# A change to a kernel

A Trainium2 kernel in raw Bass. Each change is traced through the code before it is run; then its result is given, and at the end why.

## The inputs

From the reference program:

~~~python
kernel_name = 'mk_seq_postln_d1_jaxref_r8_fe7d10'
~~~

The reference program's inputs, by name, type and shape:

~~~text
L0_attn_x: float32 [2, 1024, 128]
L0_attn_W_in: float32 [128, 512]
L0_attn_conv_w: float32 [256, 1, 4]
L0_attn_conv_b: float32 [256]
L0_attn_W_x: float32 [256, 32]
L0_attn_W_dt: float32 [256, 256]
L0_attn_b_dt: float32 [256]
L0_attn_A_log: float32 [16]
L0_attn_D: float32 [256]
L0_attn_W_out: float32 [256, 128]
L0_ffn_w_g: float32 [128, 8]
L0_ffn_c_fc: float32 [8, 128, 512]
L0_ffn_c_proj: float32 [8, 512, 128]
~~~

## The kernel

This version passes the check below. Parts that the changes do not touch are left out, as marked.

~~~python
from contextlib import ExitStack
import numpy as np
import concourse.bass as bass
from concourse import mybir
from concourse.alu_op_type import AluOpType as ALU
F32 = mybir.dt.float32
BF16 = mybir.dt.bfloat16
U32 = mybir.dt.uint32
ACT = mybir.ActivationFunctionType
AX = mybir.AxisListType
P = 128
BATCH, SEQ, D_MODEL = 2, 1024, 128
D_INNER, D_STATE, D_CONV = 256, 16, 4
TOKENS = BATCH * SEQ
DT = D_INNER // P
CH = 512
NCH = SEQ // CH
NQ = TOKENS // CH
TILES = TOKENS // P
TPC = CH // P
PAD = D_CONV - 1
N_EXP, TOP_K, D_HID = 8, 2, 512
HT = D_HID // P
NEG_INF = -1000000000.0
CAPACITY = int(TOP_K * 1.25 * TOKENS / N_EXP)
CAPACITY += CAPACITY % 2
SLOT_TILES = CAPACITY // P
assert SLOT_TILES * P == CAPACITY
SLOTS = N_EXP * CAPACITY
ROW = D_MODEL + 2
ROW_TO, ROW_WEIGHT = D_MODEL, D_MODEL + 1
RESULTS = TOP_K * TOKENS
NOWHERE = 4 * RESULTS
CLEARS = 8
PAIRS = N_EXP // 2
HALF = CAPACITY // 2
RUNS = TOP_K * TILES
EPS = 1e-05
UNITS = NCH * DT
class Tally:
    def __init__(self):
        self.n = 0
    def up(self, k=1):
        self.n += k
        return self.n
def layer_program(nc, x, W_in, channel_values, W_x, W_dt, A_log, W_out, w_g, c_fc, c_proj, out):
    with ExitStack() as ctx:
        def sb(name, shape, dt=F32):
            return ctx.enter_context(nc.sbuf_tensor(name, shape, dt))
        def sem(name):
            return ctx.enter_context(nc.semaphore(name))
        slot_rows = nc.dram_tensor("slot_rows", [SLOTS, ROW], F32, kind="Internal").ap()
        result_rows = nc.dram_tensor("result_rows", [RESULTS, D_MODEL], F32, kind="Internal").ap()
# ... lines 54 to 64 left out
        w_g_sb = sb("w_g_sb", [P, N_EXP])
# ... lines 66 to 68 left out
        selector = sb("selector", [P, 2 * D_STATE, P], BF16)
        upto = sb("upto", [P, P], BF16)
        ones = sb("ones", [P, P], BF16)
        blank = sb("blank", [P, SLOTS // P // CLEARS, ROW])
        zeros = sb("zeros", [P, RESULTS // P // CLEARS * D_MODEL])
        x_tok = sb("x_tok", [P, TILES, D_MODEL])
        x_chan = sb("x_chan", [P, TOKENS])
# ... lines 76 to 89 left out
        x1 = sent[:, 0, :, 0:D_MODEL]
        final = x_tok
        stats = sb("stats", [P, TILES, 6])
        moments = sb("moments", [P, TILES, 2])
        log_var = sb("log_var", [P, TILES])
        rstd = sb("rstd", [P, TILES])
        newton = sb("newton", [P, TILES])
        expert_number = sb("expert_number", [P, N_EXP])
        logits = sb("logits", [P, TILES, N_EXP])
        sorted_logits = sb("sorted_logits", [P, TILES, N_EXP])
        sorted_experts = sb("sorted_experts", [P, TILES, N_EXP], U32)
        expert = sb("expert", [P, TOP_K, TILES])
        chosen = sb("chosen", [P, BATCH, TOP_K, TILES // BATCH, N_EXP], BF16)
# ... lines 103 to 123 left out
        x1_chan = x_chan
# ... lines 125 to 129 left out
        psum = ctx.enter_context(nc.psum_tensor("psum", [P, 8, CH], F32))
        Y_BANK, A_BANK, B_BANK, C_BANK = 0, 4, 6, 7
        BC_BANK = [B_BANK, C_BANK, B_BANK, Y_BANK + 3]
        DT_BANK = [A_BANK, A_BANK, A_BANK, Y_BANK + 1]
# ... lines 134 to 162 left out
        dve_step = sem("dve_step")
        act_step = sem("act_step")
        gp_step = sem("gp_step")
# ... lines 166 to 174 left out
        gated = sem("gated")
        out_projected = sem("out_projected")
        residual_ready = sem("residual_ready")
        moments_ready = sem("moments_ready")
        rstd_ready = sem("rstd_ready")
        x1_ready = sem("x1_ready")
        x1_turned = sem("x1_turned")
        x1_chan_ready = sem("x1_chan_ready")
        logits_ready = sem("logits_ready")
# ... lines 184 to 186 left out
        ranks_counted = sem("ranks_counted")
        logits_copied = sem("logits_copied")
        ranks_taken = sem("ranks_taken")
# ... lines 190 to 215 left out
        LAST = BATCH * D_STATE - 1
        GROUPS = TILES // TPC
        HALF_TILES = TILES // BATCH
        COUNTS = TOP_K * HALF_TILES * N_EXP
# ... lines 220 to 233 left out
            def load_first(g, i):
                sp.dma_start(fc_sb[:, i, :], c_fc[bass.ds(2 * g + i, 1), :, :].rearrange("e p m -> p (e m)")).then_inc(fc_loaded[i], 16)
            def load_second(g, i):
                sp.dma_start(proj_sb[:, i, :, :],
                             c_proj[bass.ds(2 * g + i, 1), :, :].rearrange("e (h p) m -> p (e h) m", p=P)).then_inc(proj_loaded[i], 16)
            def load_rows(g, i):
                sp.dma_start(rows_in[:, i, :, :],
                             slot_rows[bass.ds((2 * g + i) * CAPACITY, CAPACITY), :].rearrange("(s p) d -> p s d", p=P)).then_inc(rows_loaded[i], 16)
# ... lines 242 to 269 left out
        def _(pe):
            pe.wait_ge(ident_made, 2)
            def turn_x(q):
                pe.wait_ge(x_loaded[q], 16)
                if q:
                    pe.wait_ge(x_chan_ready, q)
                for j in range(TPC):
                    last = nc.tensor.transpose(psum[:, C_BANK, j * P:(j + 1) * P], x_tok[:, TPC * q + j, :], ident[:, :])
                last.then_inc(x_turned, 1)
            def project_in(q):
                pe.wait_ge(x_chan_ready, q + 1)
                for r in range(2 * DT):
                    if q and r < DT:
                        pe.wait_ge(x_in_ready, DT * (q - 1) + r + 1)
                    elif q:
                        pe.wait_ge(z_ready, DT * (q - 1) + r - DT + 1)
                    nc.tensor.matmul(psum[:, Y_BANK + r, :], w_in_sb[:, r * P:(r + 1) * P], x_chan[:, q * CH:(q + 1) * CH],
                                     start=True, stop=True).then_inc(in_projected, 1)
            def project_bc(q):
                for k in range(DT):
                    last = nc.tensor.matmul(psum[:, BC_BANK[q], :], w_x4[:, k, :, :].rearrange("p a b -> p (a b)"),
                                            u[:, k, q * CH:(q + 1) * CH], start=(k == 0), stop=(k == DT - 1))
                last.then_inc(bc_projected, 1)
            def project_dt(q, r):
                for k in range(DT):
                    last = nc.tensor.matmul(psum[:, DT_BANK[q] + r, :], w_dt_sb[:, k, r * P:(r + 1) * P],
                                            u[:, k, q * CH:(q + 1) * CH], start=(k == 0), stop=(k == DT - 1))
                last.then_inc(dt_projected, 1)
# ... lines 298 to 323 left out
            def spread_b(i, b, c):
                n = i - D_STATE * b
                first = isinstance(i, int) and i == 0
                parts = bc_parts[:, b * SEQ + c * CH:b * SEQ + (c + 1) * CH]
                if not (first and c == 0):
                    pe.wait_ge(drive_ready, UNITS * i + DT * c)
                nc.tensor.matmul(psum[:, B_BANK, :], selector[:, bass.ds(n, 1), :].rearrange("p a b -> p (a b)"), parts,
                                 start=True, stop=True).then_inc(b_spread, 1)
            def spread_c(i, b, c):
                n = i - D_STATE * b
                first = isinstance(i, int) and i == 0
                parts = bc_parts[:, b * SEQ + c * CH:b * SEQ + (c + 1) * CH]
                if not (first and c == 0):
                    pe.wait_ge(c_ready, NCH * i + c)
                nc.tensor.matmul(psum[:, C_BANK, :], selector[:, bass.ds(n + D_STATE, 1), :].rearrange("p a b -> p (a b)"), parts,
                                 start=True, stop=True).then_inc(c_spread, 1)
            def add_to_y(i, c):
                for d in range(DT):
                    pe.wait_ge(product_ready, UNITS * i + DT * c + d + 1)
                    nc.tensor.matmul(psum[:, Y_BANK + DT * c + d, :], ident[:, :], product[:, c, d, :],
                                     start=False, stop=True, skip_group_check=True).then_inc(summed, 1)
            def start_y(b, c, channels=range(DT)):
                for d in channels:
                    t = b * SEQ + c * CH
                    nc.tensor.matmul(psum[:, Y_BANK + DT * c + d, :], diag_d[:, d, :], u[:, d, t:t + CH],
                                     start=True, stop=True, skip_group_check=True)
            def states(i, b):
                spread_b(i, b, 0)
                add_to_y(i - 2, 1)
                spread_c(i, b, 0)
                spread_b(i, b, 1)
                add_to_y(i - 1, 0)
                spread_c(i, b, 1)
# ... lines 357 to 396 left out
            OUT_BANKS = [B_BANK, C_BANK, Y_BANK, Y_BANK + 1]
            pe.wait_ge(w_late_loaded, 32)
            def project_out(g):
                pe.wait_ge(gated, DT * (g + 1))
                for j in range(TPC):
                    for k in range(DT):
                        t = (TPC * g + j) * P
                        last = nc.tensor.matmul(psum[:, OUT_BANKS[g], j * P:(j + 1) * P], z_gate[:, k, t:t + P], w_out_sb[:, k, :],
                                                start=(k == 0), stop=(k == DT - 1))
                last.then_inc(out_projected, 1)
            def turn_x1(g):
                pe.wait_ge(x1_ready, TPC * (g + 1))
                for j in range(TPC):
                    last = nc.tensor.transpose(psum[:, A_BANK + g % 2, j * P:(j + 1) * P], x1[:, TPC * g + j, :], ident[:, :])
                last.then_inc(x1_turned, 1)
            def make_logits(b):
                for g in range(NCH * b, NCH * (b + 1)):
                    pe.wait_ge(x1_chan_ready, g + 1)
                    for j in range(TPC * g, TPC * (g + 1)):
                        last = nc.tensor.matmul(psum[:, Y_BANK + 2, j * N_EXP:(j + 1) * N_EXP], x1_chan[:, j * P:(j + 1) * P], w_g_sb[:, :],
                                                start=True, stop=True)
                last.then_inc(logits_ready, 1)
            def count_choices(b):
                marks = chosen[:, b, :, :, :].rearrange("p k j e -> p (k j e)")
                at = slice(b * COUNTS, (b + 1) * COUNTS)
                pe.wait_ge(chosen_ready, b + 1)
                nc.tensor.matmul(psum[:, Y_BANK + 3, at], upto[:, :], marks, start=True, stop=True)
                nc.tensor.matmul(psum[:, A_BANK, at], ones[:, :], marks, start=True, stop=True).then_inc(ranks_counted, 1)
            pe.wait_ge(drive_ready, UNITS * (LAST + 1))
            project_out(0)
            pe.wait_ge(c_ready, NCH * (LAST + 1))
            project_out(1)
            for c in range(NCH):
                add_to_y(LAST, c)
            pe.wait_ge(scanned, UNITS * (LAST + 1))
            project_out(2)
            turn_x1(0)
            turn_x1(1)
            project_out(3)
            pe.wait_ge(gated, BATCH * UNITS)
            make_logits(0)
            pe.wait_ge(logits_copied, 1)
            count_choices(0)
            pe.wait_ge(ranks_taken, 1)
            turn_x1(2)
            turn_x1(3)
            make_logits(1)
            pe.wait_ge(x1_chan_ready, GROUPS)
            pe.wait_ge(logits_copied, 2)
            count_choices(1)
            def turn_rows(g, i):
                e = 2 * g + i
                pe.wait_ge(rows_loaded[i], 16 * (g + 1))
                if not (isinstance(e, int) and e == 0):
                    pe.wait_ge(rows_chan_ready, e)
                for s in range(SLOT_TILES):
                    last = nc.tensor.transpose(psum[:, s // TPC, (s % TPC) * P:(s % TPC + 1) * P], rows_in[:, i, s, 0:D_MODEL], ident[:, :])
                last.then_inc(rows_turned, 1)
            def first_layer(g, i):
                e = 2 * g + i
                first = isinstance(e, int) and e == 0
                pe.wait_ge(fc_loaded[i], 16 * (g + 1))
                pe.wait_ge(rows_chan_ready, e + 1)
                for h in range(HT):
                    if not (first and h < 2):
                        pe.wait_ge(hidden_ready, HT * e + h - 1)
                    for s in range(2):
                        last = nc.tensor.matmul(psum[:, 2 + 2 * (h % 2) + s, 0:HALF], fc_sb[:, i, h * P:(h + 1) * P],
                                                rows_chan[:, i, s * HALF:(s + 1) * HALF], start=True, stop=True)
                    last.then_inc(fc_done, 1)
            def second_layer(g, i):
                e = 2 * g + i
                pe.wait_ge(proj_loaded[i], 16 * (g + 1))
                pe.wait_ge(hidden_ready, HT * (e + 1))
                if not (isinstance(e, int) and e == 0):
                    pe.wait_ge(rows_out_ready, e)
                for s in range(SLOT_TILES):
                    for h in range(HT):
                        last = nc.tensor.matmul(psum[:, 6 + s // TPC, (s % TPC) * P:(s % TPC + 1) * P], hidden[i][:, h, s * P:(s + 1) * P],
                                                proj_sb[:, i, h, :], start=(h == 0), stop=(h == HT - 1))
                last.then_inc(proj_done, 1)
# ... lines 478 to 481 left out
            def expert_pair(g):
                first_layer(g, 1)
                turn_rows(g + 1, 0)
                second_layer(g, 0)
                first_layer(g + 1, 0)
                turn_rows(g + 1, 1)
                second_layer(g, 1)
# ... lines 489 to 495 left out
        def _(act):
# ... lines 497 to 501 left out
            def activate_u(q):
                for d in range(DT):
                    act.wait_ge(conv_done, DT * q + d + 1)
                    part = u[:, d, q * CH:(q + 1) * CH]
                    nc.scalar.activation(part, part, ACT.Silu).then_inc(u_ready, 1)
            def add_dt_bias(q):
                for d in range(DT):
                    act.wait_ge(dt_projected, DT * q + d + 1)
                    nc.scalar.activation(dt[:, d, q * CH:(q + 1) * CH], psum[:, DT_BANK[q] + d, :], ACT.Identity,
                                         bias=b_dt_sb[:, d:d + 1]).then_inc(dt_raw_ready, 1)
# ... lines 512 to 515 left out
            def copy_x_in(q):
                b, c = divmod(q, NCH)
                for d in range(DT):
                    act.wait_ge(in_projected, 2 * DT * q + d + 1)
                    nc.scalar.activation(x_in[:, d, b, PAD + c * CH:PAD + (c + 1) * CH], psum[:, Y_BANK + d, :],
                                         ACT.Copy).then_inc(x_in_ready, 1)
            def activate_z(q):
                for d in range(DT):
                    act.wait_ge(in_projected, 2 * DT * q + DT + d + 1)
                    nc.scalar.activation(z_gate[:, d, q * CH:(q + 1) * CH], psum[:, Y_BANK + DT + d, :],
                                         ACT.Silu).then_inc(z_ready, 1)
# ... lines 527 to 611 left out
            for c in range(NCH):
                for d in range(DT):
                    act.wait_ge(summed, UNITS * (D_STATE - 1) + DT * c + d + 1)
                    nc.scalar.activation(y_first[:, c, d, :], psum[:, Y_BANK + DT * c + d, :], ACT.Copy).then_inc(y_first_ready, 1)
                decays(D_STATE + 1, 1, [c])
            with act.Fori(D_STATE + 2, 2 * D_STATE) as i:
                decays(i, 1)
            def inverse_root(tiles, ready, value, done):
                act.wait_ge(ready, value)
                nc.scalar.activation(log_var[:, tiles], moments[:, tiles, 1], ACT.Ln, scale=-2.0).then_inc(act_step, 1)
                act.wait_ge(act_step, step.up())
                nc.scalar.activation(rstd[:, tiles], log_var[:, tiles], ACT.Exp, scale=-0.5).then_inc(done, 1)
            for b in range(BATCH):
                half = slice(HALF_TILES * b, HALF_TILES * (b + 1))
                inverse_root(half, moments_ready, b + 1, rstd_ready)
                for g in range(NCH * b, NCH * (b + 1)):
                    act.wait_ge(x1_turned, g + 1)
                    nc.scalar.activation(x1_chan[:, g * CH:(g + 1) * CH], psum[:, A_BANK + g % 2, :], ACT.Copy).then_inc(x1_chan_ready, 1)
                    tiles = slice(TPC * g, TPC * (g + 1))
                    nc.scalar.activation(sent[:, 1, tiles, 0:D_MODEL], sent[:, 0, tiles, 0:D_MODEL], ACT.Copy).then_inc(sent_copied, 1)
                act.wait_ge(above_ready, 2 * (b + 1))
                nc.scalar.activation(exps[:, :, half], above[:, :, half], ACT.Exp).then_inc(exps_ready, 1)
            act.preload_act_table(ACT.Gelu)
            def activate_hidden(g, i):
                e = 2 * g + i
                first = isinstance(g, int) and g == 0
                if not first:
                    act.wait_ge(proj_done, e - 1)
                for h in range(HT):
                    act.wait_ge(fc_done, HT * e + h + 1)
                    nc.scalar.activation(hidden[i][:, h, :].rearrange("p (s k) -> p s k", s=2),
                                         psum[:, 2 + 2 * (h % 2):4 + 2 * (h % 2), 0:HALF], ACT.Gelu).then_inc(hidden_ready, 1)
# ... lines 644 to 652 left out
        def _(gp):
# ... lines 654 to 656 left out
            nc.gpsimd.affine_select(out=ident[:, :], in_=ident[:, :], compare_op=ALU.not_equal, fill=1.0, base=0,
                                    pattern=[[-1, P]], channel_multiplier=1).then_inc(ident_made, 1)
            nc.gpsimd.memset(pick[:, :], 0.0).then_inc(gp_step, 1)
            for base in (0, 64, 96):
                gp.wait_ge(gp_step, step.up())
                nc.gpsimd.affine_select(out=pick[:, :], in_=pick[:, :], compare_op=ALU.not_equal, fill=1.0, base=-base,
                                        pattern=[[-1, 2 * D_STATE]], channel_multiplier=1).then_inc(pick_made if base == 96 else gp_step, 1)
            nc.gpsimd.memset(upto[:, :], 1.0).then_inc(gp_step, 1)
            gp.wait_ge(gp_step, step.up())
            nc.gpsimd.affine_select(out=upto[:, :], in_=upto[:, :], compare_op=ALU.is_ge, fill=0.0, base=0,
                                    pattern=[[1, P]], channel_multiplier=-1).then_inc(gp_step, 1)
            nc.gpsimd.memset(ones[:, :], 1.0).then_inc(gp_step, 1)
            nc.gpsimd.iota(expert_number[:, :], pattern=[[1, N_EXP]], base=0, channel_multiplier=0,
                           allow_small_or_imprecise_dtypes=True).then_inc(gp_step, 1)
            nc.gpsimd.memset(run_totals[:, :, :, :], 0.0).then_inc(gp_step, 1)
            nc.gpsimd.memset(run_keep[:, :, :, :], 1.0).then_inc(gp_step, 1)
            gp.wait_ge(gp_step, step.up(5))
            nc.gpsimd.memset(run_keep[:, :, :, 0:1], 0.0).then_inc(consts_made, 1)
            nc.gpsimd.memset(blank[:, :, :], 0.0).then_inc(gp_step, 1)
            gp.wait_ge(gp_step, step.up())
            nc.gpsimd.memset(blank[:, :, ROW_TO:ROW_TO + 1], float(NOWHERE)).then_inc(blanks_made, 1)
            nc.gpsimd.memset(zeros[:, :], 0.0).then_inc(blanks_made, 1)
            nc.gpsimd.iota(sent[:, :, :, ROW_TO], pattern=[[TOKENS, TOP_K], [P, TILES]], base=0, channel_multiplier=1,
                           allow_small_or_imprecise_dtypes=True).then_inc(sent_tagged, 1)
            gp.wait_ge(vectors_loaded, 16 * 2)
            for d in range(DT):
                nc.gpsimd.tensor_tensor(diag_d[:, d, :], ident[:, :], d_sb[:, d:d + 1].to_broadcast([P, P]), ALU.mult).then_inc(diag_ready, 1)
            def times_u(q):
                for d in range(DT):
                    gp.wait_ge(dt_ready, DT * q + d + 1)
                    at = slice(q * CH, (q + 1) * CH)
                    nc.gpsimd.tensor_tensor(dtu[:, d, at], dt[:, d, at], u[:, d, at], ALU.mult).then_inc(dtu_ready, 1)
            for q in range(NCH):
                times_u(q)
            def products(i):
                first = isinstance(i, int) and i == 0
                for c in range(NCH):
                    gp.wait_ge(c_ready, NCH * i + c + 1)
                    gp.wait_ge(scanned, UNITS * i + DT * (c + 1))
                    if not first:
                        gp.wait_ge(summed, UNITS * (i - 1) + DT * (c + 1))
                    nc.gpsimd.tensor_tensor(product[:, c, :, :], state[:, c, :, :],
                                            c_wide[:, c, :].unsqueeze(1).to_broadcast([P, DT, CH]), ALU.mult).then_inc(product_ready, DT)
            products(0)
            products(1)
            times_u(NCH)
            with gp.Fori(2, BATCH * D_STATE) as i:
                products(i)
            gp.wait_ge(rows_cleared, 16 * 2 * CLEARS)
            gp.wait_ge(sent_tagged, 1)
            def scatter(k, j):
                gp.indirect_dma_start(out=slot_rows, out_offset=bass.IndirectOffsetOnAxis(ap=scatter_at[:, k, j:j + 1], axis=0),
                                      in_=sent[:, k, j, :], in_offset=None, bounds_check=SLOTS - 1,
                                      oob_is_err=False).then_inc(scattered, 16)
            gp.wait_ge(slots_ready, 2)
            gp.wait_ge(sent_copied, NCH)
            for j in range(HALF_TILES):
                scatter(1, j)
            gp.wait_ge(scattered, 16 * HALF_TILES)
            for j in range(HALF_TILES):
                scatter(0, j)
            gp.wait_ge(slots_ready, 4)
            gp.wait_ge(sent_copied, GROUPS)
            for k in range(TOP_K):
                for j in range(HALF_TILES, TILES):
                    scatter(k, j)
            for g in range(PAIRS):
                for i in range(2):
                    gp.wait_ge(rows_out_ready, 2 * g + i + 1)
                    for s in range(SLOT_TILES):
                        gp.indirect_dma_start(out=result_rows, out_offset=bass.IndirectOffsetOnAxis(ap=result_at[:, i, s:s + 1], axis=0),
# ... lines 728 to 730 left out
        def _(dve):
# ... lines 732 to 734 left out
            def copy_x(q):
                dve.wait_ge(x_turned, q + 1)
                nc.vector.tensor_copy(x_chan[:, q * CH:(q + 1) * CH], psum[:, C_BANK, :]).then_inc(x_chan_ready, 1)
# ... lines 738 to 750 left out
            def take_scan_inputs(q):
                at = slice(q * CH, (q + 1) * CH)
                dve.wait_ge(bc_projected, q + 1)
                nc.vector.tensor_copy(bc_parts[:, at], psum[:, BC_BANK[q], :]).then_inc(dve_step, 1)
                high_done = step.up()
                dve.wait_ge(dve_step, high_done)
                nc.vector.tensor_tensor(bc_rest[64:, :], psum[64:, BC_BANK[q], :], bc_parts[64:, at], ALU.subtract).then_inc(dve_step, 1)
                rest_done = step.up()
                dve.wait_ge(dve_step, rest_done)
                nc.vector.tensor_copy(bc_parts[64:, at], bc_rest[64:, :]).then_inc(dve_step, 1)
                dve.wait_ge(dve_step, step.up())
                nc.vector.tensor_tensor(bc_parts[96:, at], bc_rest[96:, :], bc_parts[96:, at], ALU.subtract).then_inc(bc_taken, 1)
# ... lines 763 to 776 left out
            def finish_dt(q, d):
                dve.wait_ge(soft_ready, DT * q + d + 1)
                part = dt[:, d, q * CH:(q + 1) * CH]
                nc.vector.scalar_tensor_tensor(part, part, 0.0, soft[:, q % 2, d, :], ALU.max, ALU.add).then_inc(dt_ready, 1)
# ... lines 781 to 783 left out
            def drives(i, b, c):
                t = b * SEQ + c * CH
                if isinstance(i, int) and i == 0:
                    dve.wait_ge(dtu_ready, DT * (c + 1))
                dve.wait_ge(b_spread, NCH * i + c + 1)
                if not (isinstance(i, int) and i == 0):
                    dve.wait_ge(scanned, UNITS * (i - 1) + DT * (c + 1))
                nc.vector.tensor_tensor(drive[:, c, :, :], dtu[:, :, t:t + CH],
                                        psum[:, B_BANK, :].unsqueeze(1).to_broadcast([P, DT, CH]), ALU.mult).then_inc(drive_ready, DT)
            def scan_channels(i, c, d):
                unit = UNITS * i + DT * c + d
                dve.wait_ge(decay_ready, unit + 1)
                dve.wait_ge(drive_ready, unit + 1)
                if not (isinstance(i, int) and i == 0):
                    dve.wait_ge(product_ready, unit - UNITS + 1)
                if c:
                    dve.wait_ge(scanned, unit - DT + 1)
                before = state[:, c - 1, d, CH - 1:CH] if c else 0.0
                nc.vector.tensor_tensor_scan(state[:, c, d, :], psum[:, A_BANK + d, :], drive[:, c, d, :], before,
                                             ALU.mult, ALU.add).then_inc(scanned, 1)
            def scans(i, b, next_b):
                scan_channels(i, 0, 0)
                drives(i, b, 1)
                scan_channels(i, 0, 1)
                scan_channels(i, 1, 0)
                if next_b is not None:
                    drives(i + 1, next_b, 0)
                scan_channels(i, 1, 1)
            def gate(b, c):
                t = b * SEQ + c * CH
                for d in range(DT):
                    if b == 0:
                        dve.wait_ge(y_first_ready, DT * c + d + 1)
                        y = y_first[:, c, d, :]
                    else:
                        dve.wait_ge(summed, UNITS * LAST + DT * c + d + 1)
                        y = psum[:, Y_BANK + DT * c + d, :]
                    part = z_gate[:, d, t:t + CH]
                    nc.vector.tensor_tensor(part, part, y, ALU.mult).then_inc(gated, 1)
# ... lines 823 to 841 left out
            def take_moments(rows, g):
                tiles = slice(TPC * g, TPC * (g + 1))
                for j in range(TPC * g, TPC * (g + 1)):
                    nc.vector.bn_stats(stats[:, j, :], rows[:, j, :]).then_inc(dve_step, 1)
                first = step.up(TPC) - TPC
                for j in range(TPC):
                    dve.wait_ge(dve_step, first + j + 1)
                    nc.vector.bn_aggr(moments[:, TPC * g + j, :], stats[:, TPC * g + j, :]).then_inc(dve_step, 1)
                dve.wait_ge(dve_step, step.up(TPC))
                return nc.vector.tensor_scalar(moments[:, tiles, 1], moments[:, tiles, 1], EPS, -0.5, ALU.add, ALU.mult)
            def refine(tiles, ready, value):
                dve.wait_ge(ready, value)
                nc.vector.tensor_tensor(newton[:, tiles], rstd[:, tiles], rstd[:, tiles], ALU.mult).then_inc(dve_step, 1)
                dve.wait_ge(dve_step, step.up())
                nc.vector.tensor_tensor(newton[:, tiles], newton[:, tiles], moments[:, tiles, 1], ALU.mult).then_inc(dve_step, 1)
                dve.wait_ge(dve_step, step.up())
                nc.vector.scalar_tensor_tensor(rstd[:, tiles], newton[:, tiles], 1.5, rstd[:, tiles], ALU.add, ALU.mult).then_inc(dve_step, 1)
                dve.wait_ge(dve_step, step.up())
            def normalize(rows, g, done):
                for j in range(TPC * g, TPC * (g + 1)):
                    nc.vector.tensor_scalar(rows[:, j, :], rows[:, j, :], moments[:, j, 0:1], rstd[:, j:j + 1],
                                            ALU.subtract, ALU.mult).then_inc(done, 1)
            def first_norm_moments(g):
                tiles = slice(TPC * g, TPC * (g + 1))
                bank = [B_BANK, C_BANK, Y_BANK, Y_BANK + 1][g]
                dve.wait_ge(out_projected, g + 1)
                nc.vector.tensor_tensor(x1[:, tiles, :], x_tok[:, tiles, :],
                                        psum[:, bank, :].rearrange("p (j d) -> p j d", d=D_MODEL), ALU.add).then_inc(residual_ready, 1)
                dve.wait_ge(residual_ready, g + 1)
                take_moments(x1, g).then_inc(moments_ready if g % NCH else dve_step, 1)
                if g % NCH == 0:
                    dve.wait_ge(dve_step, step.up())
            def first_norm(b):
                refine(slice(HALF_TILES * b, HALF_TILES * (b + 1)), rstd_ready, b + 1)
                for g in range(NCH * b, NCH * (b + 1)):
                    normalize(x1, g, x1_ready)
            def chain(ins):
                ins.then_inc(dve_step, 1)
                dve.wait_ge(dve_step, step.up())
            shape = [P, TOP_K, HALF_TILES, N_EXP]
            def choose(b):
                half = slice(HALF_TILES * b, HALF_TILES * (b + 1))
                dve.wait_ge(logits_ready, b + 1)
                nc.vector.tensor_copy(logits[:, half, :],
                                      psum[:, Y_BANK + 2, HALF_TILES * N_EXP * b:HALF_TILES * N_EXP * (b + 1)].rearrange(
                                          "p (j e) -> p j e", e=N_EXP)).then_inc(logits_copied, 1)
                dve.wait_ge(logits_copied, b + 1)
                for j in range(HALF_TILES * b, HALF_TILES * (b + 1)):
                    nc.vector.max(sorted_logits[:, j, :], logits[:, j, :]).then_inc(dve_step, 1)
                first = step.up(HALF_TILES) - HALF_TILES
                for j in range(HALF_TILES):
                    at = HALF_TILES * b + j
                    dve.wait_ge(dve_step, first + j + 1)
                    nc.vector.max_index(sorted_experts[:, at, :], sorted_logits[:, at, :], logits[:, at, :]).then_inc(dve_step, 1)
                dve.wait_ge(dve_step, step.up(HALF_TILES))
                top = sorted_logits[:, half, 0:TOP_K].rearrange("p j k -> p k j")
                chain(nc.vector.tensor_copy(expert[:, :, half], sorted_experts[:, half, 0:TOP_K].rearrange("p j k -> p k j")))
                dve.wait_ge(consts_made, 1)
                nc.vector.tensor_tensor(chosen[:, b, :, :, :], expert[:, :, half].unsqueeze(3).to_broadcast(shape),
                                        expert_number[:, :].unsqueeze(1).unsqueeze(1).to_broadcast(shape), ALU.is_equal).then_inc(chosen_ready, 1)
                chain(nc.vector.tensor_scalar(peak[:, half], top[:, 0, :], NEG_INF, None, ALU.max))
                nc.vector.tensor_scalar(above[:, TOP_K, half], peak[:, half], -1.0, NEG_INF, ALU.mult, ALU.add).then_inc(above_ready, 1)
                nc.vector.tensor_tensor(above[:, 0:TOP_K, half], top, peak[:, half].unsqueeze(1).to_broadcast([P, TOP_K, HALF_TILES]),
                                        ALU.subtract).then_inc(above_ready, 1)
                for k, offset in enumerate((-1, CAPACITY)):
                    nc.vector.tensor_scalar(slot_base[:, k, half], expert[:, k, half], float(CAPACITY), float(4 * SLOTS + offset),
                                            ALU.mult, ALU.add).then_inc(dve_step, 1)
                    step.up()
                dve.wait_ge(exps_ready, b + 1)
                chain(nc.vector.tensor_tensor(denom[:, half], exps[:, 0, half], exps[:, 1, half], ALU.add))
                chain(nc.vector.scalar_tensor_tensor(denom[:, half], exps[:, TOP_K, half], float(N_EXP - TOP_K), denom[:, half], ALU.mult, ALU.add))
                chain(nc.vector.reciprocal(denom[:, half], denom[:, half]))
                chain(nc.vector.tensor_tensor(weight[:, :, half], exps[:, 0:TOP_K, half],
                                              denom[:, half].unsqueeze(1).to_broadcast([P, TOP_K, HALF_TILES]), ALU.mult))
            def place(b):
                half = slice(HALF_TILES * b, HALF_TILES * (b + 1))
                dve.wait_ge(ranks_counted, b + 1)
                at = slice(b * COUNTS, (b + 1) * COUNTS)
                chain(nc.vector.tensor_copy(run_totals[:, :, :, HALF_TILES * b + 1:HALF_TILES * (b + 1) + 1],
                                            psum[:, A_BANK, at].rearrange("p (k j e) -> p e k j", k=TOP_K, e=N_EXP)))
                flat = lambda a: a[:, :, :, :].rearrange("p a b c -> p (a b c)")
                chain(nc.vector.tensor_tensor_scan(flat(run_before), flat(run_keep), flat(run_totals), 0.0, ALU.mult, ALU.add))
                nc.vector.tensor_tensor(ranks[:, :, :, :], run_before[:, :, :, half].rearrange("p e k j -> p k j e"),
                                        psum[:, Y_BANK + 3, at].rearrange("p (k j e) -> p k j e", k=TOP_K, e=N_EXP), ALU.add).then_inc(ranks_taken, 1)
                dve.wait_ge(ranks_taken, b + 1)
                if b:
                    nc.vector.tensor_tensor(firsts[:, :, :], chosen[:, b, 1, :, :],
                                            run_before[:, :, 0, TILES].unsqueeze(1).to_broadcast(shape[:1] + shape[2:]), ALU.mult).then_inc(dve_step, 1)
                    step.up()
                chain(nc.vector.tensor_tensor(ranks[:, :, :, :], ranks[:, :, :, :], chosen[:, b, :, :, :], ALU.mult))
                if b:
                    nc.vector.tensor_reduce(first_count[:, :], firsts[:, :, :], axis=AX.X, op=ALU.add).then_inc(dve_step, 1)
                    step.up()
                chain(nc.vector.tensor_reduce(rank[:, :, half], ranks[:, :, :, :], axis=AX.X, op=ALU.add))
                if b:
                    nc.vector.tensor_tensor(first_count[:, :], first_count[:, :], rank[:, 1, half], ALU.add).then_inc(dve_step, 1)
                    step.up()
                nc.vector.tensor_tensor(slot_base[:, 0, half], slot_base[:, 0, half], rank[:, 0, half], ALU.add).then_inc(dve_step, 1)
                step.up()
                chain(nc.vector.tensor_tensor(slot_base[:, 1, half], slot_base[:, 1, half], rank[:, 1, half], ALU.subtract))
                if b:
                    nc.vector.tensor_scalar(kept[:, 0, half], rank[:, 0, half], float(CAPACITY), None, ALU.is_le).then_inc(dve_step, 1)
                    step.up()
                    chain(nc.vector.tensor_scalar(kept[:, 1, half], first_count[:, :], float(CAPACITY), None, ALU.is_le))
                else:
                    chain(nc.vector.tensor_scalar(kept[:, :, half], rank[:, :, half], float(CAPACITY), None, ALU.is_le))
                nc.vector.tensor_tensor(sent[:, :, half, ROW_WEIGHT], weight[:, :, half], kept[:, :, half], ALU.mult).then_inc(slots_ready, 1)
                nc.vector.scalar_tensor_tensor(scatter_at[:, :, half], kept[:, :, half], -float(4 * SLOTS), slot_base[:, :, half],
                                               ALU.mult, ALU.add).then_inc(slots_ready, 1)
            first_norm_moments(0)
            first_norm_moments(1)
            gate(1, 0)
            first_norm(0)
            gate(1, 1)
            first_norm_moments(2)
            choose(0)
            place(0)
            first_norm_moments(3)
            first_norm(1)
            choose(1)
            place(1)
            def copy_turned(g, i):
                e = 2 * g + i
                dve.wait_ge(rows_turned, e + 1)
                nc.vector.tensor_scalar(tags[:, bass.ds(e, 1), :, :].rearrange("p a s k -> p (a s) k"),
                                        rows_in[:, i, :, ROW_TO:ROW], 1.0, None, ALU.mult).then_inc(tags_copied, 1)
                if not (isinstance(g, int) and g == 0):
                    dve.wait_ge(fc_done, HT * (e - 1))
                nc.vector.tensor_copy(rows_chan[:, i, :], psum[:, 0:2, :].rearrange("p b c -> p (b c)")[:, 0:CAPACITY]).then_inc(rows_chan_ready, 1)
# ... lines 971 to 995 left out
            for g in range(GROUPS):
                tiles = slice(TPC * g, TPC * (g + 1))
                dve.wait_ge(results_loaded[g], 16 * TOP_K)
                chain(nc.vector.tensor_tensor(final[:, tiles, :], x1[:, tiles, :], results[:, tiles, :], ALU.add))
                chain(nc.vector.tensor_tensor(final[:, tiles, :], final[:, tiles, :],
                                              results[:, TILES + TPC * g:TILES + TPC * (g + 1), :], ALU.add))
                take_moments(final, g).then_inc(moments2_ready, 1)
# ... lines 1003 to 1007 left out
def kernel(L0_attn_x, L0_attn_W_in, L0_attn_conv_w, L0_attn_conv_b, L0_attn_W_x, L0_attn_W_dt, L0_attn_b_dt,
# ... lines 1009 to 1017 left out
    args = [nc.dram_tensor(name, a.shape, mybir.dt.from_np(a.dtype), kind="ExternalInput").ap() for name, a in arrays.items()]
    args.append(nc.dram_tensor("out", (BATCH, SEQ, D_MODEL), F32, kind="ExternalOutput").ap())
# ... lines 1020 to 1023 left out
~~~

## The check

Each version is built for the chip and then run in the instruction-level simulator with its race detector on. The run must end, and the outputs must be finite and agree with the reference within bounds. A version can fail by a data race, a semaphore race, a deadlock, NaN or inf, wrong values, a read of memory that it has not written, or a refusal by the build. The simulator fills memory that was never written with NaN and refuses most reads of bytes that still belong to an earlier tile.

## Change 1, to the kernel above

~~~diff
--- before.py
+++ after.py
@@ -69,6 +69,8 @@
         selector = sb("selector", [P, 2 * D_STATE, P], BF16)
         upto = sb("upto", [P, P], BF16)
         ones = sb("ones", [P, P], BF16)
+        ones_wide = sb("ones_wide", [P, P])
+        w_g_sum = sb("w_g_sum", [P, N_EXP])
         blank = sb("blank", [P, SLOTS // P // CLEARS, ROW])
         zeros = sb("zeros", [P, RESULTS // P // CLEARS * D_MODEL])
         x_tok = sb("x_tok", [P, TILES, D_MODEL])
@@ -96,6 +98,7 @@
         newton = sb("newton", [P, TILES])
         expert_number = sb("expert_number", [P, N_EXP])
         logits = sb("logits", [P, TILES, N_EXP])
+        mean_logits = sb("mean_logits", [P, TILES // BATCH, N_EXP])
         sorted_logits = sb("sorted_logits", [P, TILES, N_EXP])
         sorted_experts = sb("sorted_experts", [P, TILES, N_EXP], U32)
         expert = sb("expert", [P, TOP_K, TILES])
@@ -177,7 +180,11 @@
         residual_ready = sem("residual_ready")
         moments_ready = sem("moments_ready")
         rstd_ready = sem("rstd_ready")
-        x1_ready = sem("x1_ready")
+        rstd_refined = sem("rstd_refined")
+        first_x1_ready = sem("first_x1_ready")
+        second_x1_ready = sem("second_x1_ready")
+        w_g_summed = sem("w_g_summed")
+        w_g_sum_copied = sem("w_g_sum_copied")
         x1_turned = sem("x1_turned")
         x1_chan_ready = sem("x1_chan_ready")
         logits_ready = sem("logits_ready")
@@ -405,7 +412,9 @@
                                                 start=(k == 0), stop=(k == DT - 1))
                 last.then_inc(out_projected, 1)
             def turn_x1(g):
-                pe.wait_ge(x1_ready, TPC * (g + 1))
+                pe.wait_ge(residual_ready, g + 1)
+                if g >= 2:
+                    pe.wait_ge(x1_chan_ready, g - 1)
                 for j in range(TPC):
                     last = nc.tensor.transpose(psum[:, A_BANK + g % 2, j * P:(j + 1) * P], x1[:, TPC * g + j, :], ident[:, :])
                 last.then_inc(x1_turned, 1)
@@ -413,36 +422,36 @@
                 for g in range(NCH * b, NCH * (b + 1)):
                     pe.wait_ge(x1_chan_ready, g + 1)
                     for j in range(TPC * g, TPC * (g + 1)):
-                        last = nc.tensor.matmul(psum[:, Y_BANK + 2, j * N_EXP:(j + 1) * N_EXP], x1_chan[:, j * P:(j + 1) * P], w_g_sb[:, :],
+                        last = nc.tensor.matmul(psum[:, B_BANK, j * N_EXP:(j + 1) * N_EXP], x1_chan[:, j * P:(j + 1) * P], w_g_sb[:, :],
                                                 start=True, stop=True)
                 last.then_inc(logits_ready, 1)
             def count_choices(b):
                 marks = chosen[:, b, :, :, :].rearrange("p k j e -> p (k j e)")
                 at = slice(b * COUNTS, (b + 1) * COUNTS)
+                totals_at = slice((BATCH + b) * COUNTS, (BATCH + b + 1) * COUNTS)
                 pe.wait_ge(chosen_ready, b + 1)
-                nc.tensor.matmul(psum[:, Y_BANK + 3, at], upto[:, :], marks, start=True, stop=True)
-                nc.tensor.matmul(psum[:, A_BANK, at], ones[:, :], marks, start=True, stop=True).then_inc(ranks_counted, 1)
+                nc.tensor.matmul(psum[:, C_BANK, at], upto[:, :], marks, start=True, stop=True)
+                nc.tensor.matmul(psum[:, C_BANK, totals_at], ones[:, :], marks, start=True, stop=True).then_inc(ranks_counted, 1)
             pe.wait_ge(drive_ready, UNITS * (LAST + 1))
             project_out(0)
             pe.wait_ge(c_ready, NCH * (LAST + 1))
             project_out(1)
-            for c in range(NCH):
-                add_to_y(LAST, c)
             pe.wait_ge(scanned, UNITS * (LAST + 1))
+            turn_x1(0)
+            add_to_y(LAST, 0)
+            turn_x1(1)
+            nc.tensor.matmul(psum[:, C_BANK, 0:N_EXP], ones_wide[:, :], w_g_sb[:, :], start=True, stop=True).then_inc(w_g_summed, 1)
+            make_logits(0)
+            add_to_y(LAST, 1)
             project_out(2)
-            turn_x1(0)
-            turn_x1(1)
+            turn_x1(2)
+            pe.wait_ge(w_g_sum_copied, 1)
+            count_choices(0)
             project_out(3)
-            pe.wait_ge(gated, BATCH * UNITS)
-            make_logits(0)
+            turn_x1(3)
             pe.wait_ge(logits_copied, 1)
-            count_choices(0)
+            make_logits(1)
             pe.wait_ge(ranks_taken, 1)
-            turn_x1(2)
-            turn_x1(3)
-            make_logits(1)
-            pe.wait_ge(x1_chan_ready, GROUPS)
-            pe.wait_ge(logits_copied, 2)
             count_choices(1)
             def turn_rows(g, i):
                 e = 2 * g + i
@@ -623,10 +632,12 @@
                 nc.scalar.activation(rstd[:, tiles], log_var[:, tiles], ACT.Exp, scale=-0.5).then_inc(done, 1)
             for b in range(BATCH):
                 half = slice(HALF_TILES * b, HALF_TILES * (b + 1))
-                inverse_root(half, moments_ready, b + 1, rstd_ready)
                 for g in range(NCH * b, NCH * (b + 1)):
                     act.wait_ge(x1_turned, g + 1)
                     nc.scalar.activation(x1_chan[:, g * CH:(g + 1) * CH], psum[:, A_BANK + g % 2, :], ACT.Copy).then_inc(x1_chan_ready, 1)
+                inverse_root(half, moments_ready, b + 1, rstd_ready)
+                for g in range(NCH * b, NCH * (b + 1)):
+                    act.wait_ge(second_x1_ready if b else first_x1_ready, TPC * (g - NCH * b + 1))
                     tiles = slice(TPC * g, TPC * (g + 1))
                     nc.scalar.activation(sent[:, 1, tiles, 0:D_MODEL], sent[:, 0, tiles, 0:D_MODEL], ACT.Copy).then_inc(sent_copied, 1)
                 act.wait_ge(above_ready, 2 * (b + 1))
@@ -666,11 +677,12 @@
             nc.gpsimd.affine_select(out=upto[:, :], in_=upto[:, :], compare_op=ALU.is_ge, fill=0.0, base=0,
                                     pattern=[[1, P]], channel_multiplier=-1).then_inc(gp_step, 1)
             nc.gpsimd.memset(ones[:, :], 1.0).then_inc(gp_step, 1)
+            nc.gpsimd.memset(ones_wide[:, :], 1.0).then_inc(gp_step, 1)
             nc.gpsimd.iota(expert_number[:, :], pattern=[[1, N_EXP]], base=0, channel_multiplier=0,
                            allow_small_or_imprecise_dtypes=True).then_inc(gp_step, 1)
             nc.gpsimd.memset(run_totals[:, :, :, :], 0.0).then_inc(gp_step, 1)
             nc.gpsimd.memset(run_keep[:, :, :, :], 1.0).then_inc(gp_step, 1)
-            gp.wait_ge(gp_step, step.up(5))
+            gp.wait_ge(gp_step, step.up(6))
             nc.gpsimd.memset(run_keep[:, :, :, 0:1], 0.0).then_inc(consts_made, 1)
             nc.gpsimd.memset(blank[:, :, :], 0.0).then_inc(gp_step, 1)
             gp.wait_ge(gp_step, step.up())
@@ -708,7 +720,14 @@
                 gp.indirect_dma_start(out=slot_rows, out_offset=bass.IndirectOffsetOnAxis(ap=scatter_at[:, k, j:j + 1], axis=0),
                                       in_=sent[:, k, j, :], in_offset=None, bounds_check=SLOTS - 1,
                                       oob_is_err=False).then_inc(scattered, 16)
+            gp.wait_ge(rstd_refined, 1)
+            for j in range(HALF_TILES):
+                if j % TPC == 0:
+                    gp.wait_ge(x1_turned, j // TPC + 1)
+                nc.gpsimd.tensor_scalar(x1[:, j, :], x1[:, j, :], moments[:, j, 0:1], rstd[:, j:j + 1],
+                                        ALU.subtract, ALU.mult).then_inc(first_x1_ready, 1)
             gp.wait_ge(slots_ready, 2)
+            gp.wait_ge(first_x1_ready, HALF_TILES)
             gp.wait_ge(sent_copied, NCH)
             for j in range(HALF_TILES):
                 scatter(1, j)
@@ -716,6 +735,7 @@
             for j in range(HALF_TILES):
                 scatter(0, j)
             gp.wait_ge(slots_ready, 4)
+            gp.wait_ge(second_x1_ready, HALF_TILES)
             gp.wait_ge(sent_copied, GROUPS)
             for k in range(TOP_K):
                 for j in range(HALF_TILES, TILES):
@@ -849,43 +869,53 @@
                     nc.vector.bn_aggr(moments[:, TPC * g + j, :], stats[:, TPC * g + j, :]).then_inc(dve_step, 1)
                 dve.wait_ge(dve_step, step.up(TPC))
                 return nc.vector.tensor_scalar(moments[:, tiles, 1], moments[:, tiles, 1], EPS, -0.5, ALU.add, ALU.mult)
-            def refine(tiles, ready, value):
+            def refine(tiles, ready, value, done=None):
                 dve.wait_ge(ready, value)
                 nc.vector.tensor_tensor(newton[:, tiles], rstd[:, tiles], rstd[:, tiles], ALU.mult).then_inc(dve_step, 1)
                 dve.wait_ge(dve_step, step.up())
                 nc.vector.tensor_tensor(newton[:, tiles], newton[:, tiles], moments[:, tiles, 1], ALU.mult).then_inc(dve_step, 1)
                 dve.wait_ge(dve_step, step.up())
-                nc.vector.scalar_tensor_tensor(rstd[:, tiles], newton[:, tiles], 1.5, rstd[:, tiles], ALU.add, ALU.mult).then_inc(dve_step, 1)
-                dve.wait_ge(dve_step, step.up())
+                nc.vector.scalar_tensor_tensor(rstd[:, tiles], newton[:, tiles], 1.5, rstd[:, tiles], ALU.add, ALU.mult).then_inc(done or dve_step, 1)
+                if done is None:
+                    dve.wait_ge(dve_step, step.up())
+                else:
+                    dve.wait_ge(done, value)
             def normalize(rows, g, done):
                 for j in range(TPC * g, TPC * (g + 1)):
                     nc.vector.tensor_scalar(rows[:, j, :], rows[:, j, :], moments[:, j, 0:1], rstd[:, j:j + 1],
                                             ALU.subtract, ALU.mult).then_inc(done, 1)
-            def first_norm_moments(g):
+            def take_residual(g):
                 tiles = slice(TPC * g, TPC * (g + 1))
                 bank = [B_BANK, C_BANK, Y_BANK, Y_BANK + 1][g]
                 dve.wait_ge(out_projected, g + 1)
                 nc.vector.tensor_tensor(x1[:, tiles, :], x_tok[:, tiles, :],
                                         psum[:, bank, :].rearrange("p (j d) -> p j d", d=D_MODEL), ALU.add).then_inc(residual_ready, 1)
+            def first_norm_moments(g):
                 dve.wait_ge(residual_ready, g + 1)
                 take_moments(x1, g).then_inc(moments_ready if g % NCH else dve_step, 1)
                 if g % NCH == 0:
                     dve.wait_ge(dve_step, step.up())
-            def first_norm(b):
-                refine(slice(HALF_TILES * b, HALF_TILES * (b + 1)), rstd_ready, b + 1)
-                for g in range(NCH * b, NCH * (b + 1)):
-                    normalize(x1, g, x1_ready)
+            def first_refine(b):
+                refine(slice(HALF_TILES * b, HALF_TILES * (b + 1)), rstd_ready, b + 1, rstd_refined)
             def chain(ins):
                 ins.then_inc(dve_step, 1)
                 dve.wait_ge(dve_step, step.up())
             shape = [P, TOP_K, HALF_TILES, N_EXP]
             def choose(b):
                 half = slice(HALF_TILES * b, HALF_TILES * (b + 1))
+                if b == 0:
+                    dve.wait_ge(w_g_summed, 1)
+                    nc.vector.tensor_copy(w_g_sum[:, :], psum[:, C_BANK, 0:N_EXP]).then_inc(w_g_sum_copied, 1)
+                    dve.wait_ge(w_g_sum_copied, 1)
+                chain(nc.vector.tensor_tensor(mean_logits[:, :, :], moments[:, half, 0].unsqueeze(2).to_broadcast(shape[:1] + shape[2:]),
+                                              w_g_sum[:, :].unsqueeze(1).to_broadcast(shape[:1] + shape[2:]), ALU.mult))
                 dve.wait_ge(logits_ready, b + 1)
-                nc.vector.tensor_copy(logits[:, half, :],
-                                      psum[:, Y_BANK + 2, HALF_TILES * N_EXP * b:HALF_TILES * N_EXP * (b + 1)].rearrange(
-                                          "p (j e) -> p j e", e=N_EXP)).then_inc(logits_copied, 1)
+                nc.vector.tensor_tensor(logits[:, half, :],
+                                        psum[:, B_BANK, HALF_TILES * N_EXP * b:HALF_TILES * N_EXP * (b + 1)].rearrange(
+                                            "p (j e) -> p j e", e=N_EXP), mean_logits[:, :, :], ALU.subtract).then_inc(logits_copied, 1)
                 dve.wait_ge(logits_copied, b + 1)
+                chain(nc.vector.tensor_tensor(logits[:, half, :], logits[:, half, :],
+                                              rstd[:, half].unsqueeze(2).to_broadcast(shape[:1] + shape[2:]), ALU.mult))
                 for j in range(HALF_TILES * b, HALF_TILES * (b + 1)):
                     nc.vector.max(sorted_logits[:, j, :], logits[:, j, :]).then_inc(dve_step, 1)
                 first = step.up(HALF_TILES) - HALF_TILES
@@ -918,11 +948,12 @@
                 dve.wait_ge(ranks_counted, b + 1)
                 at = slice(b * COUNTS, (b + 1) * COUNTS)
                 chain(nc.vector.tensor_copy(run_totals[:, :, :, HALF_TILES * b + 1:HALF_TILES * (b + 1) + 1],
-                                            psum[:, A_BANK, at].rearrange("p (k j e) -> p e k j", k=TOP_K, e=N_EXP)))
+                                            psum[:, C_BANK, (BATCH + b) * COUNTS:(BATCH + b + 1) * COUNTS].rearrange(
+                                                "p (k j e) -> p e k j", k=TOP_K, e=N_EXP)))
                 flat = lambda a: a[:, :, :, :].rearrange("p a b c -> p (a b c)")
                 chain(nc.vector.tensor_tensor_scan(flat(run_before), flat(run_keep), flat(run_totals), 0.0, ALU.mult, ALU.add))
                 nc.vector.tensor_tensor(ranks[:, :, :, :], run_before[:, :, :, half].rearrange("p e k j -> p k j e"),
-                                        psum[:, Y_BANK + 3, at].rearrange("p (k j e) -> p k j e", k=TOP_K, e=N_EXP), ALU.add).then_inc(ranks_taken, 1)
+                                        psum[:, C_BANK, at].rearrange("p (k j e) -> p k j e", k=TOP_K, e=N_EXP), ALU.add).then_inc(ranks_taken, 1)
                 dve.wait_ge(ranks_taken, b + 1)
                 if b:
                     nc.vector.tensor_tensor(firsts[:, :, :], chosen[:, b, 1, :, :],
@@ -948,16 +979,23 @@
                 nc.vector.tensor_tensor(sent[:, :, half, ROW_WEIGHT], weight[:, :, half], kept[:, :, half], ALU.mult).then_inc(slots_ready, 1)
                 nc.vector.scalar_tensor_tensor(scatter_at[:, :, half], kept[:, :, half], -float(4 * SLOTS), slot_base[:, :, half],
                                                ALU.mult, ALU.add).then_inc(slots_ready, 1)
+            take_residual(0)
             first_norm_moments(0)
+            take_residual(1)
             first_norm_moments(1)
             gate(1, 0)
-            first_norm(0)
-            gate(1, 1)
-            first_norm_moments(2)
+            first_refine(0)
             choose(0)
             place(0)
+            gate(1, 1)
+            take_residual(2)
+            take_residual(3)
+            first_norm_moments(2)
             first_norm_moments(3)
-            first_norm(1)
+            first_refine(1)
+            for g in range(NCH, NQ):
+                dve.wait_ge(x1_turned, g + 1)
+                normalize(x1, g, second_x1_ready)
             choose(1)
             place(1)
             def copy_turned(g, i):
@@ -996,6 +1034,7 @@
             for g in range(GROUPS):
                 tiles = slice(TPC * g, TPC * (g + 1))
                 dve.wait_ge(results_loaded[g], 16 * TOP_K)
+                dve.wait_ge(first_x1_ready if g < NCH else second_x1_ready, TPC * (g % NCH + 1))
                 chain(nc.vector.tensor_tensor(final[:, tiles, :], x1[:, tiles, :], results[:, tiles, :], ALU.add))
                 chain(nc.vector.tensor_tensor(final[:, tiles, :], final[:, tiles, :],
                                               results[:, TILES + TPC * g:TILES + TPC * (g + 1), :], ALU.add))
~~~

### Trace

1. The diff, in order.
 - Three SBUF tensors: `ones_wide` [128,128] F32 (512 B per partition), `w_g_sum` [128,8] F32 (32 B), `mean_logits` [128,8,8] F32 (256 B).
 - Semaphores: `x1_ready` goes; `rstd_refined`, `first_x1_ready`, `second_x1_ready`, `w_g_summed`, `w_g_sum_copied` come.
 - PE `turn_x1` waits on `residual_ready`, plus `x1_chan_ready` for g >= 2; banks A_BANK + g % 2.
 - PE `make_logits` writes B_BANK; `count_choices` writes C_BANK, with totals at a second column range.
 - PE tail order is rewritten, with a new matmul into C_BANK 0:8.
 - ACT: the x1_chan copies move ahead of `inverse_root`, and the `sent` copies wait on the new x1 semaphores.
 - Pool: memset of `ones_wide`, `step.up(6)`, eight in-place normalizations of x1, two new waits.
 - DVE: `refine` takes `done`; `first_norm_moments` is split; `choose` corrects logits by mean and rstd; `place` reads C_BANK; the tail order is rewritten; the final loop gains a wait.

2. Space and names. Growth is 800 B per partition, which is small; part of the allocation is left out, so no total can be formed. `w_g_sum` is written by the DVE copy before its reads, with `dve.wait_ge(w_g_sum_copied, 1)` between. `mean_logits` is written inside `chain` before the subtraction. `ones_wide` is set by a Pool memset.

3. Does PE read `ones_wide` before the memset is known to be done? Pool increments: upto affine, ones, ones_wide, iota, run_totals, run_keep make six, matching `step.up(6)`. Pool waits on that value before it issues any `products`, and PE waits on `product_ready` in `add_to_y(LAST, 0)` ahead of the new matmul. The order is carried by those two waits.

4. Does the new matmul overwrite C_BANK while it is still in use? C_BANK held project_out(1). `take_residual(1)` reads it and brings `residual_ready` to 2; `turn_x1(1)` waits for 2 just before the matmul. Likewise B_BANK is read by `take_residual(0)` (value 1) before `make_logits(0)` writes columns 0:64. `make_logits(1)` writes 64:128 only after `logits_copied` 1, the DVE read of 0:64. The PSUM page of the Trainium skill forbids two engines on one bank and quadrant at once, and these waits keep them apart.

5. Are the C_BANK columns disjoint? COUNTS = 2*8*8 = 128. Ranks use 0:128 and 128:256; totals use 256:384 and 384:512. The bank is 512 fp32 wide. `count_choices(0)` overwrites 0:8 after `w_g_sum_copied` 1, so the sum has been read. `count_choices(1)` follows `ranks_taken` 1, by which time DVE has read totals and ranks of half 0. Every group there is one matmul with start and stop, so cleared written-bits lose nothing.

6. A_BANK. `turn_x1(0)` comes after `scanned` reaches UNITS*(LAST+1) = 4*32 = 128, so the scans have finished reading banks 4 and 5. For g = 2 the wait is `x1_chan_ready` 1, and for g = 3 it is 2: the ACT copy of the same bank is done. This is sound.

7. In-place x1 on Pool: does `tensor_scalar` write x1 while others read it? It waits for `rstd_refined` 1, which DVE raises after both moments of half 0, and for `x1_turned` 1 at j = 0 and 2 at j = 4. Thus bn_stats and the transposes are over. All operands are SBUF, so Pool may touch them. ACT copies `sent` after `first_x1_ready` 4 and 8. One engine increments each of the two x1 semaphores (Pool the first, DVE the second), so no wait can be met by mixed increments.

8. Now the engines' waits in the new order, DVE first. `take_residual(0)` needs `out_projected` 1, which PE gives after `gated` 2, raised by half-0 gating (left out here, as earlier code). Moments 0, `take_residual(1)` at `out_projected` 2, moments 1 raising `moments_ready` to 1. Then `gate(1, 0)` needs `summed` for LAST, c = 0.
 PE reaches that: `turn_x1(0)` waits `residual_ready` 1, then `add_to_y(LAST, 0)`. So gate(1,0) runs and `gated` becomes 6.

9. ACT at b = 0: `x1_turned` 1 and 2 come from `turn_x1(0)` and `turn_x1(1)`; copies raise `x1_chan_ready` to 2; `inverse_root` raises `rstd_ready` to 1. DVE `first_refine(0)` proceeds and raises `rstd_refined` to 1. PE runs the C_BANK matmul, `make_logits(0)` (`logits_ready` 1), `add_to_y(LAST, 1)`, and `project_out(2)` at `gated` 6, giving `out_projected` 3.

10. `choose(0)`: `w_g_summed` 1 and `logits_ready` 1 are met; `chosen_ready` becomes 1, `above_ready` 2. ACT gets past the `sent` copies through Pool's `first_x1_ready` 8 and raises `exps_ready` to 1. So `choose(0)` ends, and DVE goes to `place(0)`.

11. `place(0)` begins with `dve.wait_ge(ranks_counted, b + 1)`, value 1. Only `count_choices` increments it. On PE the order after `project_out(2)` is `turn_x1(2)`, `pe.wait_ge(w_g_sum_copied, 1)`, `count_choices(0)`. Who lets `turn_x1(2)` through? It runs `pe.wait_ge(residual_ready, g + 1)`, which is 3.

12. `residual_ready` is incremented by `take_residual` alone in the printed lines, one per call. When DVE is at `place(0)`, calls 0 and 1 have been made: the value is 2. Call 2 stands in the DVE program after `place(0)` and `gate(1, 1)`. DVE therefore waits for PE's `count_choices(0)`, while PE waits for DVE's `take_residual(2)`. Each engine takes its own instruction stream in order, and the overview page of the Trainium skill says engines meet only through semaphores, so nothing else can break the circle.

13. Could another increment supply the third? The old code waits `residual_ready, g + 1` straight after its own increment and had no other printed producer. The left-out helpers (convolve, soften, softplus, decays, copy_results) deal with other stages. The old tail did not have the circle: `count_choices(0)` came before `turn_x1(2)`.

14. Remaining places. `project_out(3)` needs `gated` 8 from `gate(1, 1)`, also after `place(0)`, but it stands after `count_choices(0)` on PE, so it adds no second circle. The normalizations of half 1 wait `x1_turned` 3 and 4. The final loop waits 4 and 8 on each semaphore, within the eight increments each.

15. Weighing: the bank moves and the Pool normalization close by their waits. The circle between `turn_x1(2)` and `place(0)` depends on no timing: PE is held at 3 with the semaphore at 2, DVE at 1 with `ranks_counted` at 0. The forecast is a deadlock, with PE and DVE stopped and the other engines draining behind them.

Verdict before the run: it deadlocks (chance of passing: 3 in 100).

### Result

The version deadlocked.

~~~text
DeadlockException: Deadlock detected!
simulate(): machine quiescent with 29 timeline(s) still parked — deadlock:
  core 0 I-1223: parked on SemWait { wait: SyncWait { sync_type: semaphore, id: 154, ant_name: Some("x1_turned"), wait_mode: sem_ge_imm, wait_value: Some(3), wait_reg: None }, receive_overhead_ns: 8 }
  core 0 I-1435: parked on SemWait { wait: SyncWait { sync_type: semaphore, id: 163, ant_name: Some("slots_ready"), wait_mode: sem_ge_imm, wait_value: Some(2), wait_reg: None }, receive_overhead_ns: 8 }
  core 0 I-2171: parked on SemWait { wait: SyncWait { sync_type: semaphore, id: 160, ant_name: Some("ranks_counted"), wait_mode: sem_ge_imm, wait_value: Some(1), wait_reg: None }, receive_overhead_ns: 7 }
[cut]
~~~

## Trying a fix

Steps 11 and 12 found it. The message's `ranks_counted` 1 is DVE in `place(0)`; `x1_turned` 3 is ACT's half-1 copy and `slots_ready` 2 is Pool's, both downstream. PE's line is cut. `count_choices(0)` must precede `turn_x1(2)`.

~~~diff
--- before.py
+++ after.py
@@ -445,7 +445,7 @@
             add_to_y(LAST, 1)
             project_out(2)
-            turn_x1(2)
             pe.wait_ge(w_g_sum_copied, 1)
             count_choices(0)
+            turn_x1(2)
             project_out(3)
             turn_x1(3)
~~~

`count_choices(0)` now needs only `choose(0)`, so `place(0)` ends, `gate(1, 1)` raises `gated` to 8 and `take_residual(2)` raises `residual_ready` to 3. `turn_x1(2)`, `project_out(3)` and `turn_x1(3)` then follow. No semaphore count or space changes, and A_BANK and C_BANK keep their guards. A race in the half-1 tail, or logits corrected too coarsely for the expert choice, could have been hidden; both look unlikely. Chance of passing: 88 in 100.

The patched version passed the check.

The run confirms that the new order ends with right values and no race; it was not run on a chip. The patch cures the circle and gives up only turning group 2 ahead of `count_choices(0)`. "`count_choices(0)` must precede `turn_x1(2)`" is too strong: by the code, `take_residual(2)` directly ahead of `place(0)` on DVE would also break the circle, a place not tried.

## Why change 1 failed

The deciding rule comes from the code's waits and the overview page of the Trainium skill: each engine has its own instruction stream, and they synchronize only through semaphores. Before the change, `turn_x1(2)` waited for normalized rows that DVE made after `place(0)`, but PE issued it after `count_choices(0)`. The change issues it ahead of `count_choices(0)` and also moves group 2's residual addition, which stood before `choose(0)` and `place(0)` on DVE, to after them. A chip would hang likewise; not run.

The trace in hindsight. Steps 11 and 12 decided it, and the patched version's pass bears them out.

Step 15 is false in "the other engines draining behind them": the message shows further timelines parked, and by the code ACT stops in its half-1 copies and Pool before its scatters.

Step 13 rests partly on left-out helpers when it says they "deal with other stages"; the deadlock and the patched version's pass together settle that no other third increment of `residual_ready` arrived. Step 8 takes the half-0 gating from left-out code; DVE's reaching `place(0)` bears it out. Step 1 counts "two new waits" on Pool, but the diff adds four wait lines there, on `rstd_refined`, `x1_turned`, `first_x1_ready` and `second_x1_ready`; nothing in the verdict rests on that count. The trace named no second fault, and the patched version showed none.

To carry over. When work is reordered on engines that wait on each other, write their new orders side by side and check that each wait's last needed increment stands, on the engine that gives it, before any wait that depends on what the waiter does after its own wait.
